# A change to a kernel

A Trainium2 kernel in raw Bass. Each change is traced through the code before it is run; then its result is given, and at the end why.

## The inputs

The reference program's inputs, by name, type and shape:

~~~text
x: float32 [64, 32, 512]
cond_128: float32 [64, 128]
fside_S_0: float32 [32]
L0_cond_W0: float32 [128, 128]
L0_cond_b0: float32 [128]
L0_cond_W1: float32 [128, 128]
L0_cond_b1: float32 [128]
L0_cond_W2: float32 [128, 8]
L0_cond_b2: float32 [8]
L0_cond_weight: float32 [8, 32, 32, 1]
L0_cond_bias_k: float32 [8, 32]
L0_ffn_W_gate: float16 [1792, 512]
L0_ffn_W_up: float16 [1792, 512]
L0_ffn_W_down: float16 [512, 1792]
L1_cond_weight: float32 [32, 8, 9]
L1_cond_c_weight: float32 [32, 128]
L1_ffn_W_base: float32 [512, 512]
L1_ffn_b_base: float32 [512]
L1_ffn_W_router: float32 [8, 512]
L1_ffn_A_stack: float32 [8, 16, 512]
L1_ffn_B_stack: float32 [8, 512, 16]
L2_cond_W0: float32 [128, 128]
L2_cond_b0: float32 [128]
L2_cond_W1: float32 [128, 128]
L2_cond_b1: float32 [128]
L2_cond_W2: float32 [128, 8]
L2_cond_b2: float32 [8]
L2_cond_weight: float32 [8, 32, 32, 1]
L2_cond_bias_k: float32 [8, 32]
L2_ffn_router_weight: float32 [64, 512]
L2_ffn_router_bias: float32 [64]
L2_ffn_expert_bias: float32 [64, 512]
L3_cond_W0: float32 [128, 128]
L3_cond_b0: float32 [128]
L3_cond_W1: float32 [128, 128]
L3_cond_b1: float32 [128]
L3_cond_W2: float32 [128, 8]
L3_cond_b2: float32 [8]
L3_cond_weight: float32 [8, 32, 32, 1]
L3_cond_bias_k: float32 [8, 32]
L3_ffn_weight: float32 [512, 512]
L3_ffn_bias: float32 [512]
L3_ffn_gate_w: float32 [8, 512]
L3_ffn_in_channel_scale: float32 [8, 512]
L3_ffn_out_channel_scale: float32 [8, 512]
~~~

## The kernel

This version passes the check below. Parts that the changes do not touch are left out, as marked.

~~~python
from contextlib import ExitStack
import concourse.bass as bass
from concourse import mybir
F32 = mybir.dt.float32
F32R = mybir.dt.float32r
ALU = mybir.AluOpType
ACT = mybir.ActivationFunctionType
AX = mybir.AxisListType.X
P = 128
D = 512
S = D // P
ROWS = 32
NB = 64
TB = P // ROWS
NT = NB // TB
GT = 4
G = NT // GT
GB = GT * TB
TOK = GT * P
K = 8
HID = 128
FF = 1792
M = FF // P
E1, RANK, TOP1 = 8, 16, 2
LORA_SCALE = 32.0 / RANK
AR = E1 * RANK + E1
E2 = 64
LOWEST = -3.0e38
E3 = 8
NPAD = 96
QUAD = 32
TAPS, PAD = 9, 4
CB = 3
DT, CG = 4, 8
Q = ROWS // CG
WIN = 64
ds = bass.ds
def build(nc, A, out):
    ctx = ExitStack()
    with ctx:
        def sb(name, shape, dt=F32):
            return ctx.enter_context(nc.sbuf_tensor(name, shape, dt))
        def sem(name):
            return ctx.enter_context(nc.semaphore(name))
        def views(t, *widths):
            at, out = 0, []
            for w in widths:
                out.append(t[:, at:at + w])
                at += w
            return out
# ... lines 51 to 53 left out
        with ExitStack() as first:
            cS = [first.enter_context(nc.sbuf_tensor(f"cS{n}", [P, GT, D], F32)) for n in range(2)]
        c_hi = sb("c_hi", [P, S, TOK], F32R)
        c_lo = sb("c_lo", [P, S, TOK], F32R)
        with ExitStack() as first:
            def sb0(name, dt):
                return first.enter_context(nc.sbuf_tensor(name, [P, 2, TOK], dt))
            silu, hff, h_hi, h_lo = sb0("silu", F32), sb0("hff", F32), sb0("h_hi", F32R), sb0("h_lo", F32R)
        with ExitStack() as first:
            cS += [first.enter_context(nc.sbuf_tensor(f"cS{n}", [P, GT, D], F32)) for n in (2, 3)]
# ... lines 64 to 71 left out
        with ExitStack() as early:
            pack_d = early.enter_context(nc.sbuf_tensor("pack_d", [P, 3 * HID + 3 * K], F32))
            h1 = early.enter_context(nc.sbuf_tensor("h1", [P, 3, NB], F32))
            h2 = early.enter_context(nc.sbuf_tensor("h2", [P, 3, NB], F32))
            att_m = early.enter_context(nc.sbuf_tensor("att_m", [NB, 3, NT * K], F32))
            strip2 = early.enter_context(nc.sbuf_tensor("strip2", [NB, TB, ROWS], F32))
            place2 = early.enter_context(nc.sbuf_tensor("place2", [NB, G, TB], F32))
            strip_sum = early.enter_context(nc.sbuf_tensor("strip_sum", [NB, 2, GT], F32))
            group_sum = early.enter_context(nc.sbuf_tensor("group_sum", [NB, 3, G], F32))
# ... lines 81 to 99 left out
        with ExitStack() as first:
            wl0 = first.enter_context(nc.sbuf_tensor("wl0", [P, M, 2 * S * P + D], F32R))
# ... lines 102 to 106 left out
        with ExitStack() as first:
            def sb1(name, shape):
                return first.enter_context(nc.sbuf_tensor(name, shape, F32))
# ... lines 110 to 134 left out
        y_dram = nc.dram_tensor("y_dram", (2, NB, ROWS * S, WIN), F32).ap()
        w_dram = nc.dram_tensor("w_dram", (ROWS, S, CB * P), F32).ap()
        x_dram = nc.dram_tensor("x_dram", (NB * ROWS, D), F32).ap()
        bias_dram = nc.dram_tensor("bias_dram", (NB, 4, ROWS), F32).ap()
        ps = ctx.enter_context(nc.psum_tensor("ps", [P, 8, 512], F32))
        def bank(i):
            return ps[:, i, :]
        def halves(g):
            return (c_hi_odd, c_lo_odd) if g % 2 else (c_hi, c_lo)
        halves_x = prod[:].rearrange("p j k o -> p (j k o)").rearrange("p (r h s c) -> p r h s c", r=2, h=2, s=S)
        blk_odd = prod[:].rearrange("p j k o -> p (j k o)")[:, 0:TOK].rearrange("p (j n) -> p j n", j=GT)
        bias_odd = prod[:].rearrange("p j k o -> p (j k o)")[:, TOK:2 * TOK]
        def bias_of(l, g):
            return bias_odd if l == 3 and g % 2 else bias_bc[:]
        def bias_ready(l, g):
            if l < 3:
                return s_bias_bc[l], 16 * (g + 1)
            return (s_bias3_odd if g % 2 else s_bias3_even), 16 * (g // 2 + 1)
        early_x = stg[:].rearrange("p q b n -> p (q b n)")
        def xT(g):
            if g < 2:
                return early_x[:, g * GT * D:(g + 1) * GT * D].rearrange("p (b n) -> p b n", b=TB)
            return xs[:] if g == 2 else osc[:]
        def blk_of(l, g):
            return blk_odd if l == 3 and g % 2 else blk
        exps3, shares3 = [bank(4)[:, n * P:n * P + GT * E3].rearrange("p (j e) -> p j e", e=E3) for n in (2, 3)]
        def cT3(g):
            return xs if g % 2 else cT
        terms = silu[:, 0]
        prod0 = hff[:].rearrange("p b (j k o) -> p (b j) k o", k=K, o=ROWS)
# ... lines 165 to 200 left out
        s_cond_mm = [sem(f"s_cond_mm{i}") for i in range(4)]
        s_cT = [sem(f"s_cT{i}") for i in range(4)]
        s_product = [sem(f"s_product{i}") for i in range(4)]
        s_x_new = [sem(f"s_x_new{i}") for i in range(4)]
        s_c_hi = sem("s_c_hi")
        s_c_lo_even = sem("s_c_lo_even")
        s_c_lo_odd = sem("s_c_lo_odd")
        s_gate = sem("s_gate")
        s_up = sem("s_up")
        s_silu = sem("s_silu")
        s_h = sem("s_h")
# ... lines 212 to 262 left out
        COND = {0: 0, 2: 1, 3: 2}
        UPPER = [4, 5, 6, 7]
# ... lines 265 to 267 left out
        def order2(g):
            return tuple((max(g - 1, 0) + n) % GT for n in range(GT))
        def base2(g):
            return GT if g == 0 else 0
        def experts_bank(g, j):
            return bank((5, 6, 7, g)[j])
        def cT2(g):
            return cS[G - 1] if g == 0 else cT
        HALVES = (slice(0, D // 2), slice(D // 2, D))
        STG = 16 * Q * DT
        WLOADS = 16 * 2 * CB * Q
        LOADS1 = 16 * 10
        @block.sync
        def _(sp):
# ... lines 282 to 287 left out
            def bias(l, g):
                if l == 3 and g == 0:
                    sp.wait_ge(s_cT[1], G * S)
                elif l == 3 and g == 1:
                    for r in range(2):
                        sp.wait_ge(s_y[r], 16 * 2 * G)
                elif l == 3:
                    sp.wait_ge(s_cT[3], (g - 1) * S)
                elif l > 0 or g > 0:
                    before, done = (l, g * S) if g else (l - 1, G * S)
                    sp.wait_ge(s_cT[before], done)
                src = bias_dram[g * GB:(g + 1) * GB, l, :].unsqueeze(0).broadcast_to([P, GB, ROWS])
                dst = bias_of(l, g).rearrange("p (b o) -> p b o", o=ROWS)
                sp.dma_start(dst, src).then_inc(bias_ready(l, g)[0], 16)
            def regroup(g):
                for r in range(2):
                    sp.wait_ge(s_y[r], 16 * 2 * (g + 1))
                if g:
                    sp.wait_ge(s_cond_mm[1], g * Q)
                for dt in range(DT):
                    at = 2 - (dt + 1) // 2
                    for q in range(Q):
                        src = y_dram[(dt + 1) % 2, g * GB:(g + 1) * GB, q * P // Q:(q + 1) * P // Q, :]
                        sp.dma_start(stg[dt * ROWS:(dt + 1) * ROWS, q, :, at:at + WIN],
                                     src.rearrange("b p c -> p b c")).then_inc(s_staged[1], 16)
            def put_back(g):
                for j in range(g * GT, (g + 1) * GT):
                    sp.wait_ge(s_parted, j + 1)
                    dst = y_dram[:, j * TB:(j + 1) * TB].rearrange("h b (c s) n -> (b c) h (s n)", s=S)
                    sp.dma_start(dst, halves_x[:, j % 2].rearrange("p h s c -> p h (s c)")).then_inc(s_y[j % 2], 16)
            def spill(g):
                sp.wait_ge(s_x_new[1], GT * (g + 1))
                dst = x_dram[g * TOK:(g + 1) * TOK].rearrange("(j p) n -> p j n", p=P)
                sp.dma_start(dst, x_all[:, g * GT:(g + 1) * GT, :]).then_inc(s_x_dram[g], 16)
            def fetch(g):
                sp.wait_ge(s_x_dram[g], 16)
                if g == 0:
                    sp.wait_ge(s_cond_mm[1], G * Q)
                if g == 2:
                    sp.wait_ge(s_cond_mm[0], G * S)
                for j in range(GT):
                    src = x_dram[(g * GT + j) * P:(g * GT + j + 1) * P].rearrange("(b i) n -> i b n", b=TB)
                    sp.dma_start(xT(g)[j * ROWS:(j + 1) * ROWS], src).then_inc(s_xT[g], 16)
# ... lines 331 to 352 left out
            bias(1, 0)
            sp.wait_ge(s_up, (G - 1) * M + 6)
            for n in range(4):
                at, h, to = n * ROWS, n // 2, n % 2
# ... lines 357 to 365 left out
            bias(1, 2)
            sp.wait_ge(s_up, G * M)
            for dst, src in ((eb2, "eb2"), (inc3, "inc3"), (outc3, "outc3"), (wsg, "wsg"),
                             (wr2, "wr2"), (wr3, "wr3")):
# ... lines 370 to 388 left out
                    if j < NT - 1:
                        sp.dma_start(od[:, j, :], x_all[:, j, :]).then_inc(s_out, 16)
            sp.dma_start(od[:, NT - 1, HALVES[0]], x_all[:, NT - 1, HALVES[0]]).then_inc(s_out, 16)
            sp.wait_ge(s_tail, 1)
            sp.dma_start(od[:, NT - 1, HALVES[1]], x_all[:, NT - 1, HALVES[1]]).then_inc(s_out, 16)
            sp.wait_ge(s_out, 16 * (NT + 1))
        @block.gpsimd
        def _(pool):
            pool.memset(wconv[:], 0.0).then_inc(s_wconv_zero, 1)
            def weights(m0, m1):
                for m in range(m0, m1):
                    pool.dma_start(wl0[:, m, :], A["wl0"][m]).then_inc(s_slice[m], 16)
            chain = [0]
            def step(ins):
                chain[0] += 1
                ins.then_inc(s_pool_step, 1)
                pool.wait_ge(s_pool_step, chain[0])
            def mix(i, q):
                a = att_bc[:, i, q * GT * K:(q + 1) * GT * K].rearrange("p (j k) -> p j k", k=K)
                step(pool.tensor_tensor(prod[:], a.unsqueeze(3).broadcast_to([P, GT, K, ROWS]),
                                        wk[:, i].unsqueeze(1).broadcast_to([P, GT, K, ROWS]), ALU.mult))
                for n in (4, 2):
                    step(pool.tensor_tensor(prod[:, :, 0:n], prod[:, :, 0:n], prod[:, :, n:2 * n], ALU.add))
                step(pool.tensor_tensor(agg[:, i, q * GT:(q + 1) * GT], prod[:, :, 0], prod[:, :, 1], ALU.add))
            def split_c(g):
                for s in (0, 2):
                    pool.wait_ge(s_c_hi, S * g + s + 1)
                    pool.tensor_tensor(c_lo[:, s], cT[:, s], c_hi[:, s].bitcast(F32), ALU.subtract).then_inc(s_c_lo_even, 1)
            def block_diagonal(l, g):
                if l == 3 and g > 0:
                    if g > 1:
                        pool.wait_ge(s_cond_mm[l], (g - 1) * S)
                elif not isinstance(g, int) or g > 0:
                    pool.wait_ge(s_cond_mm[l], g * S)
                elif l > 0:
                    pool.wait_ge(s_cond_mm[0], G * S)
                dst = blk_of(l, g)
                pool.tensor_tensor(dst[:].rearrange("p j (b o) -> p j b o", b=TB),
                                   agg[:, COND[l], ds(g * GT, GT)].unsqueeze(2).broadcast_to([P, GT, TB, ROWS]),
                                   bmask.unsqueeze(1).unsqueeze(3).broadcast_to([P, GT, TB, ROWS]),
                                   ALU.mult).then_inc(s_blk[l], 1)
            built = [0]
            def mask(o, a, b, op):
                built[0] += 1
                pool.tensor_tensor(o, a, b, op).then_inc(s_masks2, 1)
                pool.wait_ge(s_masks2, built[0])
            pool.wait_ge(s_pack_b, 16)
            member = jmask.rearrange("b (g r k) -> b g r k", g=G, k=K)[:, :, :, 0]
            slot = selrep.rearrange("b (c o) -> b c o", c=TB)[:, :, 0]
            mask(strip_sum[:, 0:2], member[:, 0:2], member[:, 2:4], ALU.add)
            two = [strip_sum[:, n].unsqueeze(2).broadcast_to([NB, GT, ROWS]) for n in range(2)]
            mask(strip2[:], two[0], two[1], ALU.add)
            rows = member.rearrange("b g r -> b r g")
            mask(group_sum[:, 0:2], rows[:, 0:2], rows[:, 2:4], ALU.add)
            mask(group_sum[:, 2], group_sum[:, 0], group_sum[:, 1], ALU.add)
            mask(place2[:], group_sum[:, 2].unsqueeze(2).broadcast_to([NB, G, TB]),
                 slot.unsqueeze(1).broadcast_to([NB, G, TB]), ALU.mult)
            pool.wait_ge(s_pack_d, 16)
            weights(0, 3)
            pool.wait_ge(s_pack_c, 16)
            pool.wait_ge(s_attT, 1)
            pool.tensor_tensor(terms.rearrange("p (b o) -> p b o", o=ROWS),
                               attT[:, 0, 0:GB].unsqueeze(2).broadcast_to([P, GB, ROWS]),
                               kbias[:, 0:ROWS].unsqueeze(1).broadcast_to([P, GB, ROWS]), ALU.mult).then_inc(s_terms, 1)
            split_c(0)
            weights(3, M)
            pool.wait_ge(s_att_bc, 2)
            for q in range(1, G):
                mix(0, q)
            for i in (1, 2):
                for q in range(G):
                    mix(i, q)
            for n, (dt, at) in enumerate(((0, 1), (DT - 1, WIN))):
                pool.memset(stg[dt * ROWS:(dt + 1) * ROWS, :, :, at:at + 1], 0.0).then_inc(s_pad, 1)
                pool.wait_ge(s_pad, n + 1)
            def part(g):
                pool.wait_ge(s_x_new[0], GT * (g + 1))
                for j in range(g * GT, (g + 1) * GT):
                    if j >= 2:
                        pool.wait_ge(s_y[j % 2], 16 * (j // 2))
                    pool.tensor_copy(halves_x[:, j % 2],
                                     x_all[:, j, :].rearrange("p (s c h) -> p h s c", s=S, h=2)).then_inc(s_parted, 1)
            for g in range(1, G):
                block_diagonal(0, g)
                split_c(g)
                part(g - 1)
            def base_bias(g):
                for j in range(g * GT, (g + 1) * GT):
                    pool.tensor_tensor(x_all[:, j, :], x_all[:, j, :], bbase[:], ALU.add).then_inc(s_base_bias, 1)
            pool.wait_ge(s_weights1, LOADS1)
            pool.wait_ge(s_parted, NT - GT)
            for g in range(G - 1):
                base_bias(g)
            block_diagonal(3, 0)
            part(G - 1)
            pool.wait_ge(s_parted, NT)
            base_bias(G - 1)
            pool.wait_ge(s_weights23, LOADS23)
            pool.wait_ge(s_w_hi, 3)
            half = P // 2
            pool.wait_ge(s_base_bias, NT)
            for n, (w, src) in enumerate(((in_w, inc3), (out_w, outc3))):
                pool.tensor_tensor(w[half:P], src[half:P], w[half:P].bitcast(F32), ALU.subtract).then_inc(s_w_lo, 1)
                pool.wait_ge(s_w_lo, n + 1)
            for r in range(2):
                pool.wait_ge(s_y[r], 16 * 2 * G)
            block_diagonal(3, 1)
            pool.wait_ge(s_hmT, G)
            pool.memset(rcat[:], 0.0).then_inc(s_rcat_zero, 1)
            def add_scaled(g):
                pool.wait_ge(s_x_new[2], GT * (g + 1))
                pool.wait_ge(s_cS_scaled, GT * (g + 1))
                pool.dma_start(x_all[:, g * GT:(g + 1) * GT, :], cS[g][:], accum_op=ALU.add).then_inc(s_cS_added[g], 16)
            for g in range(G):
                add_scaled(g)
            def split_x(g):
                hi, lo = halves(g)
                if g == 1:
                    pool.wait_ge(s_cS_added[3], 16)
                for s in (0, 2):
                    pool.wait_ge(s_scaled_hi, S * g + s + 1)
                    pool.tensor_tensor(lo[:, s], cT3(g)[:, s], hi[:, s].bitcast(F32), ALU.subtract).then_inc(s_scaled_lo_even, 1)
            def bias_3(g):
                pool.wait_ge(s_cond_mm[3], S * (g + 1))
                pool.dma_start(x_all[:, g * GT:(g + 1) * GT, :], A["bias3"].unsqueeze(1).broadcast_to([P, GT, D]),
                               accum_op=ALU.add).then_inc(s_bias3[g], 16)
            def finish_3(g, js):
                pool.wait_ge(s_bias3[g], 16)
                for j in js:
                    pool.wait_ge(s_rescaled, g * GT + j + 1)
                    xg = x_all[:, g * GT + j, :]
                    pool.tensor_tensor(xg, xg, t1[:, j], ALU.add).then_inc(s_x_new[3], 1)
            bias_3(0)
            block_diagonal(3, 2)
            split_x(0)
            bias_3(1)
            block_diagonal(3, 3)
            for g in range(G - 1):
                finish_3(g, range(GT - 1))
                split_x(g + 1)
                finish_3(g, [GT - 1])
                if g + 2 < G:
                    bias_3(g + 2)
            finish_3(G - 1, range(GT - 1))
            pool.wait_ge(s_rescaled, NT)
            n = HALVES[0]
            pool.tensor_tensor(x_all[:, NT - 1, n], x_all[:, NT - 1, n], t1[:, GT - 1, n], ALU.add).then_inc(s_x_new[3], 1)
        @block.tensor
        def _(pe):
            def mm(o, l, r, start=True, stop=True):
                return pe.matmul(o, l, r, start=start, stop=stop)
            def cols(j):
                return slice(j * P, (j + 1) * P)
            pe.wait_ge(s_pack_a, 16)
            for i in range(3):
                mm(bank(i)[:, 0:NB], net_w0[:, i * HID:(i + 1) * HID], condT).then_inc(s_mlp, 1)
            pe.wait_ge(s_pack_d, 16)
            for i in range(3):
                pe.wait_ge(s_gelu, i + 1)
                mm(bank(3 + i)[:, 0:NB], net_w1[:, i * HID:(i + 1) * HID], h1[:, i]).then_inc(s_mlp, 1)
            for i in range(3):
                pe.wait_ge(s_gelu, 3 + i + 1)
                mm(bank(6)[0:NB, i * K:(i + 1) * K], h2[:, i], net_w2[:, i * K:(i + 1) * K]).then_inc(s_mlp, 1)
            pe.wait_ge(s_set, 2)
            for n in range(5):
                mm(bank(7)[:, 0:P], ones[:], ones[:])
            pe.wait_ge(s_att, 7)
            mm(bank(3)[:, 0:NT * K], selrep, att_m[:, 0]).then_inc(s_att_spread, 1)
            pe.wait_ge(s_pack_c, 16)
            pe.transpose(bank(0)[:, 0:NB], att_m[:, 0], ident[0:NB, 0:NB]).then_inc(s_att_turned, 1)
            pe.wait_ge(s_att, 9)
            mm(bank(2)[:, 0:NT * K], strip2[:].rearrange("b c o -> b (c o)"), att_m[:, 1])
            mm(bank(2)[:, NT * K:2 * NT * K], selrep, att_m[:, 2]).then_inc(s_att_spread, 1)
            for i in (1, 2):
                ins = pe.transpose(bank(1)[:, (i - 1) * NB:i * NB], att_m[:, i], ident[0:NB, 0:NB])
            ins.then_inc(s_att_turned, 1)
            pe.wait_ge(s_terms, 1)
            mm(bank(0), ones[:], terms).then_inc(s_bias0, 1)
            def nothing():
                pass
            def cond_chunk(l, g, s, b):
                for j in range(GT):
                    x = x_all[:, g * GT + j, cols(s)] if l == 3 else xs[:, j, cols(s)]
                    ins = mm(bank(b)[:, cols(j)], x, blk_of(l, g)[:, j])
                ins.then_inc(s_cond_mm[l], 1)
            def cond(l, g, banks, before):
                if l == 3:
                    pe.wait_ge(s_cS_added[g], 16)
                else:
                    pe.wait_ge(s_staged[l], 16 * (g + 1))
                pe.wait_ge(s_blk[l], g + 1)
                for s, b in enumerate(banks):
                    before[s]()
                    cond_chunk(l, g, s, b)
            def gate_up(g, m):
                n = g * M + m
                pe.wait_ge(s_slice[m], 16)
                if m >= 2:
                    pe.wait_ge(s_h, n - 1)
                b = 4 + 2 * (m % 2)
                for u, done in ((0, s_gate), (1, s_up)):
                    passes = [(c, s) for s in range(S) for c in (c_hi, c_lo)]
                    arriving = m == 0 and u == 0
                    if arriving:
                        passes = [(c, s) for c in (c_hi, c_lo) for s in range(S)]
                    for c, s in passes:
                        if arriving and c is c_hi:
                            pe.wait_ge(s_c_hi, S * g + s + 1)
                        if arriving and c is c_lo:
                            pe.wait_ge(s_c_lo_odd if s % 2 else s_c_lo_even, 2 * g + s // 2 + 1)
                        first, last = s == 0 and c is c_hi, s == S - 1 and c is c_lo
                        ins = mm(bank(b + u), wl0[:, m, cols(u * S + s)], c[:, s], first, last)
                    ins.then_inc(done, 1)
            def down(g, m):
                pe.wait_ge(s_h_lo, g * M + m + 1)
                w = wl0[:, m, 2 * S * P:2 * S * P + D]
                for j in range(GT):
                    mm(bank(j), h_hi[:, m % 2, cols(j)], w, start=m == 0, stop=False)
                    ins = mm(bank(j), h_lo[:, m % 2, cols(j)], w, start=False, stop=m == M - 1)
                    if m == M - 1:
                        ins.then_inc(s_product[0], 1)
            def conv(g, q):
                if q == 0:
                    pe.wait_ge(s_staged[1], STG * (g + 1))
                for h in range(2):
                    ins = mm(bank(4 + q)[h * WIN:(h + 1) * WIN].rearrange("p (b a) -> p b a", a=ROWS),
                             wconv[:, q].rearrange("p t r o -> p (t r o)"),
                             stg[:, q, :, 1 + h * ROWS:1 + (h + 1) * ROWS])
                ins.then_inc(s_cond_mm[1], 1)
            def layer0(g, more):
                for m in range(M):
                    gate_up(g, m)
                    if m >= 1 and (more or m < M - 1):
                        down(g, m - 1)
                pe.wait_ge(s_h, g * M + M - 1)
                if more:
                    cond(0, g + 1, UPPER, [nothing, nothing, lambda: pe.wait_ge(s_h, g * M + M), nothing])
                else:
                    pe.wait_ge(s_wconv, WLOADS)
                    conv(0, 0)
                    conv(0, 1)
                    down(g, M - 2)
                    pe.wait_ge(s_h, g * M + M)
                    conv(0, 2)
                    conv(0, 3)
                down(g, M - 1)
            pe.wait_ge(s_staged[0], 16)
            for ready, js in ((s_blk_half, (0, 1)), (s_blk[0], (2, 3))):
                pe.wait_ge(ready, 1)
                for s in range(S):
                    for j in js:
                        ins = mm(bank(4 + s)[:, cols(j)], xs[:, j, cols(s)], blk[:, j])
                    if 3 in js:
                        ins.then_inc(s_cond_mm[0], 1)
            pe.wait_ge(s_attT, 2)
            for l, i in COND.items():
                mm(bank(1)[0:NB, l * ROWS:(l + 1) * ROWS], attT[:, i], kbias[:, i * ROWS:(i + 1) * ROWS])
            mm(bank(1)[0:NB, ROWS:2 * ROWS], condT, cwT)
            for b in range(TB):
                ins = mm(bank(1)[b * ROWS:(b + 1) * ROWS, P:P + NT], kbias[:, COND[2] * ROWS:(COND[2] + 1) * ROWS],
                         attT[:, COND[2]].rearrange("p (t b) -> p b t", b=TB)[:, b])
            ins.then_inc(s_bias_mm, 1)
            with pe.Fori(0, G - 1) as g:
                layer0(g, True)
            layer0(G - 1, False)
            def lora_a_router(g):
                pe.wait_ge(s_weights1, LOADS1)
                pe.wait_ge(s_cT[1], GT * g + GT)
                for j in range(GT):
                    for s in range(S):
                        ins = mm(bank(4 + j)[:, 0:AR], cT[:, s, cols(j)], war[:, s], s == 0, s == S - 1)
                ins.then_inc(s_lora_a, 1)
            def base(g, js, chunks=range(S)):
                for j in js:
                    for s in chunks:
                        mm(bank(j), cT[:, s, cols(j)], wbase[:, s], s == 0, False)
            def turn_hm(g, b):
                for j in range(GT):
                    ins = pe.transpose(bank(b)[:, cols(j)], hm[:, j], ident)
                ins.then_inc(s_hm_turned, 1)
            def lora_b(g):
                pe.wait_ge(s_hmT, g + 1)
                for j in range(GT):
                    mm(bank(j), hmT[:, cols(j)], wlb[:], False, True).then_inc(s_product[1], 1)
            def layer1(g):
                base(g, range(GT))
                pe.wait_ge(s_hm, g + 1)
                for q in range(Q - 1):
                    conv(g + 1, q)
                pe.wait_ge(s_turned1, Q * (g + 1) + 1)
                turn_hm(g, 4)
                conv(g + 1, Q - 1)
                lora_b(g)
                lora_a_router(g + 1)
                pe.wait_ge(s_x_new[1], GT * (g + 1))
            def mix_rows(g, places):
                for n in places:
                    j = order2(g)[n]
                    at = slice(j * ROWS, (j + 1) * ROWS)
                    if g == 1:
                        pe.wait_ge(s_x_new[1], GT * (G - 1) + j + 1)
                    if g >= 2 and n == GT - 1:
                        pe.wait_ge(s_x_new[2], GT * (g - 1))
                    for b in range(TB):
                        ins = mm(bank(base2(g) + j)[b * ROWS:(b + 1) * ROWS], agg[at, 1, g * GT + b], xT(g)[at, b])
                    ins.then_inc(s_cond_mm[2], 1)
            def turn_c(g, places=range(GT)):
                for n in places:
                    j = order2(g)[n]
                    pe.wait_ge(s_cS, GT * g + n + 1)
                    for s in range(S):
                        ins = pe.transpose(bank(base2(g) + j)[:, cols(s)], cS[g][:, j, cols(s)], ident)
                    ins.then_inc(s_c_turned, 1)
            def router2(g):
                pe.wait_ge(s_cT[2], GT * (g + 1))
                for s in range(S):
                    c = cT2(g)[:, s].rearrange("p (a h n) -> p h a n", a=2, h=2)
                    for h in range(2):
                        ins = mm(bank(4)[h * E2:(h + 1) * E2, 0:2 * P], wr2[:, s, 0:E2], c[:, h], s == 0, s == S - 1)
                ins.then_inc(s_router2, 1)
            def turn_logits2(g):
                pe.wait_ge(s_lgT2, g + 1)
                for a in range(2):
                    ins = pe.transpose(bank(4)[:, (2 + a) * P:(3 + a) * P], lgT2[:, cols(a)], ident)
                ins.then_inc(s_logits2, 1)
            def turn_weights(g):
                pe.wait_ge(s_wcat, g + 1)
                for a in range(2):
                    ins = pe.transpose(bank(4)[:, cols(a)], wcat[:, 2 * a:2 * a + 2].rearrange("p j e -> p (j e)"), ident)
                ins.then_inc(s_wcat_turned, 1)
            def experts2(g, a):
                pe.wait_ge(s_wT2, g + 1)
                for h in range(2):
                    e = slice(h * E2, (h + 1) * E2)
                    mm(experts_bank(g, 2 * a + h), wT2[e, cols(a)], eb2[e]).then_inc(s_product[2], 1)
            def last1(g):
                base(g, (0, 1))
                pe.wait_ge(s_hm, g + 1)
                turn_hm(g, 3)
                pe.wait_ge(s_xT[0], 16 * GT)
                pe.wait_ge(s_pool_step, MIXED2)
                mix_rows(0, range(GT))
                base(g, (2,))
                turn_c(0)
                pe.wait_ge(s_hmT, g + 1)
                base(g, (3,), (0, 1))
                pe.wait_ge(s_weights23, LOADS23)
                router2(0)
                base(g, (3,), (2,))
                turn_logits2(0)
                base(g, (3,), (3,))
                lora_b(g)
                turn_weights(0)
                pe.wait_ge(s_xT[1], 16 * GT)
                mix_rows(1, (0, 1))
                experts2(0, 0)
                mix_rows(1, (2, 3))
                turn_c(1)
            def layer2(g):
                if g:
                    turn_c(g + 1, (0, 1))
                    pe.wait_ge(s_x_new[2], GT * g)
                    mm(bank(7), ones[:], eb2[:])
                    turn_c(g + 1, (2, 3))
                    turn_weights(g)
                    experts2(g, 0)
                pe.wait_ge(s_cT[2], GT * (g + 1) + 1)
                experts2(g, 1)
                router2(g + 1)
                if g + 2 < G:
                    pe.wait_ge(s_xT[g + 2], 16 * GT)
                    mix_rows(g + 2, (0, 1, 2))
                turn_logits2(g + 1)
                if g + 2 < G:
                    mix_rows(g + 2, (3,))
            def last2(g):
                pe.wait_ge(s_cS_added[0], 16)
                pe.wait_ge(s_blk[3], 1)
                for s in ORDER3:
                    if s == ORDER3[-1]:
                        pe.wait_ge(s_x_new[2], GT * g)
                    cond_chunk(3, 0, s, s)
                turn_weights(g)
                experts2(g, 0)
                pe.wait_ge(s_cT[3], 1)
                experts2(g, 1)
                router3(0)
            def router3(g):
                pe.wait_ge(s_cT[3], S * (g + 1))
                for s in range(S):
                    for j in range(GT):
                        ins = mm(bank(4)[j * QUAD:(j + 1) * QUAD, 0:P], wr3[:, s, 0:QUAD], cT3(g)[:, s, cols(j)],
                                 s == 0, s == S - 1)
                ins.then_inc(s_router3, 1)
            def turn_logits3(g):
                pe.wait_ge(s_lgT3, g + 1)
                pe.transpose(bank(4)[:, P:2 * P], lgT, ident).then_inc(s_logits3, 1)
            def sign_product(g, j, chunks=range(S)):
                hi, lo = halves(g)
                if chunks[0] == 0:
                    pe.wait_ge(s_osc, GT * g + j + 1)
                passes = [(part, s) for s in chunks for part in (hi, lo)]
                if j == 0:
                    passes = [(part, s) for part in (hi, lo) for s in chunks]
                for part, s in passes:
                    if j == 0 and part is hi:
                        pe.wait_ge(s_scaled_hi, S * g + s + 1)
                    if j == 0 and part is lo:
                        pe.wait_ge(s_scaled_lo_odd if s % 2 else s_scaled_lo_even, 2 * g + s // 2 + 1)
                    first, last = s == 0 and part is hi, s == S - 1 and part is lo
                    ins = mm(bank(j), part[:, s, cols(j)], sgn[:, s], first, last)
                if last:
                    ins.then_inc(s_product[3], 1)
            def turn_routing(g):
                pe.wait_ge(s_rcat, g + 1)
                for j in range(GT):
                    ins = pe.transpose(bank(5)[:, cols(j)], rcat[:, j], ident)
                ins.then_inc(s_rcat_turned, 1)
            def in_scales(g):
                pe.wait_ge(s_wT3, g + 1)
                for s in range(S):
                    mm(bank(4 + s), in_w[:, cols(s)], wT[:]).then_inc(s_in_scale, 1)
            def out_scales(g, js=range(GT)):
                for j in js:
                    if g == 0:
                        pe.wait_ge(s_cT[3], S + j + 1)
                    if g:
                        pe.wait_ge(s_rescaled, GT * (g - 1) + j + 1)
                    mm(bank(j), wT[:, cols(j)], out_w[:]).then_inc(s_out_scale, 1)
            def cond3(g, second):
                free = [(lambda s=s: pe.wait_ge(s_scaled, S * (g - 1) + s + 1)) for s in range(S)]
                cond(3, g, UPPER, [free[0], lambda: (second(), free[1]()), free[2], free[3]])
# ... lines 821 to 845 left out
            for g in range(G - 1):
# ... lines 847 to 859 left out
                if g + 2 < G:
                    cond3(g + 2, lambda: out_scales(g + 1, (3,)))
                else:
                    sign_product(g + 1, 0)
                    out_scales(g + 1, (3,))
# ... lines 865 to 867 left out
            for h, n in enumerate(HALVES):
                for s in range(S):
                    for part in halves(G - 1):
                        ins = mm(bank(GT - 1 + h)[:, n], part[:, s, cols(GT - 1)], sgn[:, s, n],
                                 s == 0 and part is halves(G - 1)[0], s == S - 1 and part is halves(G - 1)[1])
                ins.then_inc(s_product[3], 1)
        @block.scalar
        def _(act):
            def copy(o, i):
                return act.activation(o, i, ACT.Copy)
# ... lines 878 to 898 left out
            def split_c(g):
                for s in range(S):
                    act.wait_ge(s_cT[0], S * g + s + 1)
                    copy(c_hi[:, s], cT[:, s]).then_inc(s_c_hi, 1)
            def layer0(g, more):
                for m in range(M):
                    n = g * M + m
                    act.wait_ge(s_gate, n + 1)
                    act.activation(silu[:, m % 2], bank(4 + 2 * (m % 2)), ACT.Silu).then_inc(s_silu, 1)
                    act.wait_ge(s_h, n + 1)
                    copy(h_hi[:, m % 2], hff[:, m % 2]).then_inc(s_h_hi, 1)
                if more:
                    split_c(g + 1)
# ... lines 912 to 918 left out
            def exp(s_ready, s_done, g, width):
                act.wait_ge(s_ready, g + 1)
                act.activation(ex[:, :, 0:width], lg[:, :, 0:width], ACT.Exp).then_inc(s_done, 1)
            for g in range(G):
                exp(s_shifted1, s_exp1, g, E1)
                act.wait_ge(s_hm_turned, g + 1)
                copy(hmT[:], bank(4 if g < G - 1 else 3)).then_inc(s_hmT, 1)
                if g == 2:
                    act.wait_ge(s_weights23, LOADS23)
# ... lines 928 to 931 left out
            def rows_out(g, places):
                for n in places:
                    j = order2(g)[n]
                    act.wait_ge(s_cond_mm[2], GT * g + n + 1)
                    act.activation(cS[g][:, j], bank(base2(g) + j), ACT.Identity,
                                   bias=biasN[:, g * GT + j:g * GT + j + 1]).then_inc(s_cS, 1)
# ... lines 938 to 957 left out
            for g in range(G):
# ... lines 959 to 964 left out
                def high(n):
                    act.wait_ge(s_scaled, S * g + n + 1)
                    if g == 1 and n == 0:
                        act.wait_ge(s_cS_added[2], 16)
                    copy(halves(g)[0][:, n], cT3(g)[:, n]).then_inc(s_scaled_hi, 1)
                def out_scale(j):
                    act.wait_ge(s_out_scale, GT * g + j + 1)
                    copy(osc[:, j], bank(j)).then_inc(s_osc, 1)
# ... lines 973 to 983 left out
        def _(dve):
            def tt(o, a, b, op):
                return dve.tensor_tensor(o, a, b, op)
# ... lines 987 to 1012 left out
            for n in range(2):
# ... lines 1014 to 1022 left out
                tt(blk[:, js].rearrange("p j (b o) -> p j b o", b=TB), agg[:, 0, js].unsqueeze(2).broadcast_to(half),
                   bmask.unsqueeze(1).unsqueeze(3).broadcast_to(half), ALU.mult).then_inc(s_blk_half if n == 0 else s_blk[0], 1)
            def cond(l, g, banks):
                dve.wait_ge(*bias_ready(l, g))
                for s in range(S):
                    dve.wait_ge(s_cond_mm[l], S * g + s + 1)
                    tt(cT[:, s], bank(banks[s]), bias_bc[:], ALU.add).then_inc(s_cT[l], 1)
            def cond1(g):
                def turn(q):
                    dve.wait_ge(s_cond_mm[1], Q * g + q + 1)
                    if q >= 2:
                        dve.wait_ge(s_cT[1], Q * g + q - 1)
                    dve.transpose(tr[:, q % 2], bank(4 + q)).then_inc(s_turned1, 1)
                def add(q):
                    dve.wait_ge(s_turned1, Q * g + q + 1)
                    t = tr[:, q % 2].rearrange("p (b s o) -> p s b o", s=S, o=CG)
                    v = bias_bc[:].rearrange("p (b o) -> p b o", o=ROWS)[:, :, q * CG:(q + 1) * CG]
                    o = cT[:].rearrange("p s (b o) -> p s b o", o=ROWS)[:, :, :, q * CG:(q + 1) * CG]
                    tt(o, t, v.unsqueeze(1).broadcast_to([P, S, GB, CG]), ALU.add).then_inc(s_cT[1], 1)
                dve.wait_ge(s_bias_bc[1], 16 * (g + 1))
                for two in ((0, 1), (2, 3)):
# ... lines 1044 to 1047 left out
            def residual(l, g, js=range(GT)):
                for j in js:
                    dve.wait_ge(s_product[l], GT * g + j + 1)
                    xt = x_all[:, ds(g * GT + j, 1), :]
                    tt(xt, xt, bank(j).unsqueeze(1), ALU.add).then_inc(s_x_new[l], 1)
            def split_c(g):
                for s in (1, 3):
                    dve.wait_ge(s_c_hi, S * g + s + 1)
                    tt(c_lo[:, s], cT[:, s], c_hi[:, s].bitcast(F32), ALU.subtract).then_inc(s_c_lo_odd, 1)
            def layer0(g, more):
                for m in range(M):
                    n = g * M + m
                    dve.wait_ge(s_silu, n + 1)
                    dve.wait_ge(s_up, n + 1)
                    tt(hff[:, m % 2], silu[:, m % 2], bank(5 + 2 * (m % 2)), ALU.mult).then_inc(s_h, 1)
                    dve.wait_ge(s_h_hi, n + 1)
                    tt(h_lo[:, m % 2], hff[:, m % 2], h_hi[:, m % 2].bitcast(F32), ALU.subtract).then_inc(s_h_lo, 1)
                if more:
                    cond(0, g + 1, UPPER)
                    split_c(g + 1)
                else:
                    cond1(0)
                dve.wait_ge(s_x, 16)
# ... lines 1071 to 1078 left out
            def bc(v, n):
                return v.unsqueeze(2).broadcast_to([P, GT, n])
            def alone():
                dve.memset(scrap[:], 0.0)
            def linker(base, per, g):
                n = [0]
                def link(ins, apart=False):
                    n[0] += 1
                    ins.then_inc(s_dve_step, 1)
                    dve.wait_ge(s_dve_step, base + per * g + n[0])
                    if apart:
                        alone()
                link.count = n
                return link
# ... lines 1093 to 1127 left out
            def store_c(g):
                for n, j in enumerate(order2(g)):
                    dve.wait_ge(s_c_turned, GT * g + n + 1)
                    dve.tensor_copy(cT2(g)[:, :, j * P:(j + 1) * P],
                                    bank(base2(g) + j).rearrange("p (s n) -> p s n", s=S)).then_inc(s_cT[2], 1)
            route1(G - 1)
            store_c(0)
# ... lines 1135 to 1157 left out
            def final2(g):
                for j in range(GT):
                    dve.wait_ge(s_product[2], GT * g + j + 1)
                    xt = x_all[:, g * GT + j, :]
                    dve.scalar_tensor_tensor(xt, experts_bank(g, j), stat[:, 2, j:j + 1], xt, ALU.mult,
                                             ALU.add).then_inc(s_x_new[2], 1)
            def cond3(g, chunks):
                dve.wait_ge(*bias_ready(3, g))
                for n, (s, b) in enumerate(chunks):
                    dve.wait_ge(s_cond_mm[3], S * g + n + 1)
                    tt(cT3(g)[:, s], bank(b), bias_of(3, g), ALU.add).then_inc(s_cT[3], 1)
            for g in range(G):
                route2(g)
# ... lines 1171 to 1173 left out
                if g + 1 < G:
                    store_c(g + 1)
                else:
                    cond3(0, [(s, s) for s in ORDER3])
                final2(g)
# ... lines 1179 to 1197 left out
            def scale_in(g, chunks):
                for s in chunks:
                    dve.wait_ge(s_in_scale, S * g + s + 1)
                    tt(cT3(g)[:, s], cT3(g)[:, s], bank(4 + s), ALU.mult).then_inc(s_scaled, 1)
            def split_x(g, s):
                hi, lo = halves(g)
                if g == 1:
                    dve.wait_ge(s_cS_added[3], 16)
                dve.wait_ge(s_scaled_hi, S * g + s + 1)
                tt(lo[:, s], cT3(g)[:, s], hi[:, s].bitcast(F32), ALU.subtract).then_inc(s_scaled_lo_odd, 1)
            def scale_out(g, js):
                for j in js:
                    dve.wait_ge(s_product[3], GT * g + j + 1)
                    if g:
                        dve.wait_ge(s_x_new[3], GT * (g - 1) + j + 1)
                    tt(t1[:, j], osc[:, j], bank(j), ALU.mult).then_inc(s_rescaled, 1)
# ... lines 1214 to 1241 left out
def kernel(**inputs):
# ... lines 1243 to 1245 left out
    v = {n: np.asarray(a) for n, a in inputs.items()}
    def cols(a):
        return a.reshape(*a.shape[:-1], P, S).swapaxes(-1, -2).reshape(a.shape)
    def rows(a):
        return a.reshape(P, S, a.shape[-1])
    def everywhere(a):
        return np.broadcast_to(a, (P, *a.shape))
    conds = ("L0_cond_", "L2_cond_", "L3_cond_")
    def nets(what):
        return [v[c + what] for c in conds]
    def padded(a, n):
        o = np.zeros((*a.shape[:-1], n), a.dtype)
        o[..., :a.shape[-1]] = a
        return o
    b2 = np.broadcast_to(np.concatenate([v[c + "b2"] for c in conds]), (NB, 3 * K))
    wk = np.stack([np.tile(v[c + "weight"][..., 0].transpose(2, 0, 1), (TB, 1, 1)) for c in conds], 1)
    kbias = np.stack([np.tile(v[c + "bias_k"], (NT, 1)) for c in conds], 1)
# ... lines 1263 to 1276 left out
    def four(a):
        o = np.zeros((4, P // 4, a.shape[1]), a.dtype)
        o[:, :a.shape[0]] = a
        return o.reshape(P, -1)
    gu = np.stack([v["L0_ffn_W_gate"], v["L0_ffn_W_up"]])
    gu = gu.reshape(2, M, P, P, S).transpose(1, 3, 0, 4, 2).reshape(M, P, 2 * S * P)
    dn = cols(np.ascontiguousarray(v["L0_ffn_W_down"].T)).reshape(M, P, D)
    def beside(*parts):
        return np.concatenate([a.reshape(a.shape[0], -1) for a in parts], 1)
    a_r = np.concatenate([v["L1_ffn_A_stack"].reshape(E1 * RANK, D), v["L1_ffn_W_router"]])
    host = {
        "x": cols(v["x"].reshape(NB * ROWS, D)),
        "pack_a": beside(v["cond_128"].T, *nets("W0"), *nets("b0"), *nets("b1")),
        "pack_d": beside(*nets("W1"), *nets("W2")),
        "pack_b": beside(b2, selrep, jmask, np.broadcast_to(v["fside_S_0"], (NB, ROWS))),
        "pack_c": beside(wk, kbias, bmask, np.eye(P, dtype=np.float32), v["L1_cond_c_weight"].T),
        "bbase": everywhere(cols(v["L1_ffn_b_base"])), "wl0": np.concatenate([gu, dn], 2),
        "wconv": wconv.reshape(P, CB, P), "wbase": cols(rows(v["L1_ffn_W_base"].T)), "war": rows(a_r.T),
        "wlb": cols(v["L1_ffn_B_stack"].transpose(0, 2, 1).reshape(E1 * RANK, D)),
        "wr2": padded(rows(v["L2_ffn_router_weight"].T), NPAD), "rb2": everywhere(v["L2_ffn_router_bias"]),
        "eb2": np.tile(cols(v["L2_ffn_expert_bias"]), (2, 1)),
        "wr3": padded(rows(v["L3_ffn_gate_w"].T), NPAD),
        "wsg": cols(rows(v["L3_ffn_weight"].T)), "bias3": everywhere(cols(v["L3_ffn_bias"])),
        "inc3": four(cols(v["L3_ffn_in_channel_scale"])), "outc3": four(cols(v["L3_ffn_out_channel_scale"])),
    }
    nc = bacc.Bacc("TRN2", target_bir_lowering=False, num_devices=1)
    arrays, aps = {}, {}
    for name, a in host.items():
        a = np.ascontiguousarray(a)
        arrays["in_" + name] = a
        aps[name] = nc.dram_tensor("in_" + name, a.shape, mybir.dt.from_np(a.dtype), kind="ExternalInput").ap()
    out = nc.dram_tensor("out_x", (NB * ROWS, D), F32, kind="ExternalOutput").ap()
# ... lines 1309 to 1313 left out
~~~

## The check

Each version is built for the chip and then run in the instruction-level simulator with its race detector on. The run must end, and the outputs must be finite and agree with the reference within bounds. A version can fail by a data race, a semaphore race, a deadlock, NaN or inf, wrong values, a read of memory that it has not written, or a refusal by the build. The simulator fills memory that was never written with NaN and refuses most reads of bytes that still belong to an earlier tile. The race detector takes semaphore waits and drains, with what follows from them, as order. Queue order serves between TensorE's matmuls and transposes, except in the row-tile case below; on another engine it does not order a compute instruction's write after an earlier compute instruction's read, whatever the distance. It also counts as data races, when nothing orders them, two engines on one PSUM bank and 32-partition quadrant, reads included; two matmuls from different row tiles of one tiling mode into one bank and quadrant; and two Pool instructions in which different Q7 cores both read or both write the same 16 partitions, the cores being counted from each operand's start partition. A wait on an engine's compute instruction covers its earlier compute instructions. Most reads of SBUF or PSUM bytes last written under another tensor's name are refused, padding included.

## Change 1, to the kernel above

~~~diff
--- before.py
+++ after.py
@@ -586,19 +586,25 @@
                 if m >= 2:
                     pe.wait_ge(s_h, n - 1)
                 b = 4 + 2 * (m % 2)
-                for u, done in ((0, s_gate), (1, s_up)):
-                    passes = [(c, s) for s in range(S) for c in (c_hi, c_lo)]
-                    arriving = m == 0 and u == 0
-                    if arriving:
-                        passes = [(c, s) for c in (c_hi, c_lo) for s in range(S)]
-                    for c, s in passes:
-                        if arriving and c is c_hi:
-                            pe.wait_ge(s_c_hi, S * g + s + 1)
-                        if arriving and c is c_lo:
-                            pe.wait_ge(s_c_lo_odd if s % 2 else s_c_lo_even, 2 * g + s // 2 + 1)
-                        first, last = s == 0 and c is c_hi, s == S - 1 and c is c_lo
-                        ins = mm(bank(b + u), wl0[:, m, cols(u * S + s)], c[:, s], first, last)
-                    ins.then_inc(done, 1)
+                def product(u, c, s):
+                    first, last = s == 0 and c is c_hi, s == S - 1 and c is c_lo
+                    ins = mm(bank(b + u), wl0[:, m, cols(u * S + s)], c[:, s], first, last)
+                    if last:
+                        ins.then_inc((s_gate, s_up)[u], 1)
+                if m == 0:
+                    for s in range(S):
+                        pe.wait_ge(s_c_hi, S * g + s + 1)
+                        product(0, c_hi, s)
+                        product(1, c_hi, s)
+                    for s in range(S):
+                        pe.wait_ge(s_c_lo_odd if s % 2 else s_c_lo_even, 2 * g + s // 2 + 1)
+                        product(0, c_lo, s)
+                        product(1, c_lo, s)
+                    return
+                for u in range(2):
+                    for s in range(S):
+                        product(u, c_hi, s)
+                        product(u, c_lo, s)
             def down(g, m):
                 pe.wait_ge(s_h_lo, g * M + m + 1)
                 w = wl0[:, m, 2 * S * P:2 * S * P + D]
~~~

### Trace

1. The diff has one hunk, in `gate_up`.
 - It removes the `for u, done` loop with its `passes` and `arriving` logic, including the waits on `s_c_hi`, `s_c_lo_even` and `s_c_lo_odd`.
 - It adds `product(u, c, s)`, one matmul into `bank(b + u)` from `wl0` and `c_hi` or `c_lo`. On the last one it increments `s_gate` or `s_up`.
 - It adds the `m == 0` branch, which interleaves u=0 (bank 4) and u=1 (bank 5) for each chunk, then returns.
 - It adds the `m > 0` branch, with the order u, s, hi/lo.

2. Flags and counts. For each u, `first` is true at s=0 with `c_hi`, and `last` is true at s=3 with `c_lo`. With m=0 the issue order is (0,hi,0), (1,hi,0), (0,hi,1), (1,hi,1) up to (1,hi,3), then (0,lo,0) to (1,lo,3). Each bank gets exactly one start matmul, issued first in that bank, and one stop matmul, issued last. The two open groups lie in banks 4 and 5. The Trainium skill's PSUM page says a starting matmul clears only the written bits of its own 2 KiB bank, so neither group disturbs the other. Each u increments its semaphore once per m, so `s_gate` and `s_up` still reach n + 1. The counts agree.

3. The m > 0 branch. At m=1, b=6: the order is (0,hi,0), (0,lo,0), (0,hi,1) and so on, then u=1. That is the old non-arriving order. At m=2, b=4 and `s_h` >= n - 1 has been waited. With n = 2 that is 1, so DVE's product of m=0 has read bank 5. At m=13, b=6 and the wait covers m=11. Nothing moved here.

4. Names and operands. `product` closes over `b`, `m` and `g`, and is called within the same invocation. `c is c_hi` compares the same Python objects as before. `wl0[:, 0, cols(S + s)]` is the up weight of slice 0, under `pe.wait_ge(s_slice[m], 16)`. Operands keep their shapes, and each output is a full bank of 512 fp32. A `return` inside the traced body of `Fori` only ends a Python call.

5. Do the u=1 matmuls read `c_hi` or `c_lo` too early? (1,hi,s) follows `s_c_hi` >= 4g + s + 1, which ACT gives after copying chunk s. (1,lo,s) follows the even or odd wait at 2g + s//2 + 1: s=0 gives even 2g+1, s=1 odd 2g+1, s=2 even 2g+2, s=3 odd 2g+2. Pool does s in (0, 2) and DVE s in (1, 3), so each threshold names the right chunk. The reads are ordered.

6. When may bank 5 be overwritten at m=0? Its earlier users for group g+1 come from `layer0(g, True)`. The PE queue runs `cond(0, g + 1, UPPER, ...)`, whose chunk s writes `bank(UPPER[s])`: chunk 0 bank 4, chunk 1 bank 5, chunk 2 bank 6, chunk 3 bank 7. Then comes `down(g, M-1)`, then `gate_up(g+1, 0)`. The readers of those banks are on DVE: `tt(cT[:, s], bank(banks[s]), bias_bc[:], ALU.add).then_inc(s_cT[l], 1)`. So chunk 1 reads bank 5 and carries `s_cT[0]` to 4(g+1) + 2.

7. Take g=0, moving to group 1. DVE chunk 0 reads bank 4 and raises `s_cT[0]` to 5. ACT's `split_c(1)` waits for `S * g + s + 1` = 5, copies `c_hi[:, 0]` and raises `s_c_hi` to 5. PE in `gate_up(1, 0)` waits for `s_c_hi` >= 5. It issues (0,hi,0) into bank 4, whose DVE read is done, then immediately `product(1, c_hi, 0)` into bank 5 with start set.

8. Is DVE's read of bank 5 for chunk 1 ordered before that write? The chain to PE is `s_cT[0]` = 5, then `s_c_hi` = 5, and it covers only DVE chunk 0. Chunk 1 ends at `s_cT[0]` = 6, which ACT waits for only before its second copy, giving `s_c_hi` = 6. PE's wait for 6 stands after the first bank 5 write in queue order. The chain does not include the read.

9. Could another wait close it?
 - `down(0, M-1)` waits on `s_h_lo` >= 14. DVE issues that h_lo before `cond(0, g + 1, UPPER)`, so it says nothing of chunk 1.
 - `s_slice[0]` is a DMA wait met long before.
 - The m=0 call skips the `s_h` wait, and `s_h` would concern the earlier products anyway.
 - `cond` on PE waits before writing its banks, not after they are read.
 None covers DVE's chunk 1 read.

10. What the old code had. All of u=0 came first, with waits up to `s_c_hi` >= 4g + 4 and all four low parts. By then ACT had passed `s_cT[0]` >= 4g + 4, so all of banks 4 to 7 had been read before bank 5 was touched. The interleave removes exactly that cover for the first bank 5 matmul. The later ones, (1,hi,1) onward, follow `s_c_hi` >= 4g + 2 and are covered.

11. Overlap in time. After DVE chunk 0, DVE starts chunk 1 while ACT copies 512 elements; the two run side by side. If the ACT copy and semaphore hops, and PE's `down(g, M-1)`, end before DVE finishes, the matmul hits the bank during the read. Otherwise it lands just after, still unordered. The PSUM page requires guarding by bank and quadrant, and the detector goes by semaphore order, so timing does not rescue it. If the matmul did win, `cT` chunk 1 could also take wrong data.

12. Middle and last trips: g=1 to 2 gives thresholds 9 against 10, and g=2 to 3 gives 13 against 14. The same gap appears in each. For group 0 the DVE lines that read banks 4 to 7 are partly left out, so no finding rests on them.

13. Deadlock: PE waits on `s_c_hi` and the low parts, produced by ACT, Pool and DVE from `s_cT`. None of these waits on `s_gate` or `s_up` of the same group first. DVE's `split_c(g + 1)` precedes its next `s_silu` wait, and ACT's `split_c(g + 1)` precedes its `s_gate` wait. No cycle arises.

14. Weighing: flags, counts, operands and progress hold. The unordered pair is DVE's chunk 1 read of bank 5 in `cond(0, g + 1, UPPER)` against PE's `product(1, c_hi, 0)` write. It exists on every schedule and recurs for groups 1 to 3. Wrong values are possible only if the matmul overtakes the read, so they rank behind. The forecast is a data race on PSUM bank 5.

Verdict before the run: it fails with a data race (chance of passing: 4 in 100).

### Result

The version failed with a data race.

~~~text
PsumBankConflict: PSUM bank conflict (core 0): PE WRITE(ps) and the earlier DVE READ(ps) both use PSUM bank 5, partitions 0-31, and nothing orders them: the earlier instruction is DVE instruction #19 and engine PE is only synchronized with DVE instructions through #18.
Prior Instruction I-2750 : DVE TensorTensor wait:S[s_cond_mm0]>=2 out=[dt.float32@cT_set+512:[[2048, 128], [1, 512]]] in=[dt.float32@ps_set+2560:[[4096, 128], [1, 512]], dt.float32@bias_bc_set:[[512, 128], [1, 512]]] op=AluOpType.add  update:S[s_cT0]++1
Current Instruction I-680 :  PE Matmult out=[dt.float32@ps_set+2560:[[4096, 128], [1, 512]]] in=[dt.float32r@c_hi_set:[[2048, 128], [1, 512]], dt.float32r@wl0_set+512:[[21504, 128], [1, 128]]] start_tensor_calc=True stop_tensor_calc=False tile_size=(128, 128) tile_position=(0, 0) 
~~~

## Trying a fix

Steps 8 and 10 found it. I-2750, waiting for `s_cond_mm0` at 2, is group 0's chunk 1 read of bank 5, DVE #19; PE is synchronized through #18. I-680 is `product(1, c_hi, 0)`. It needs `s_cT[0]` at `S * g + 2`, after bank 4's first matmul.

~~~diff
--- before.py
+++ after.py
@@ -596,4 +596,6 @@
                         pe.wait_ge(s_c_hi, S * g + s + 1)
                         product(0, c_hi, s)
+                        if s == 0:
+                            pe.wait_ge(s_cT[0], S * g + 2)
                         product(1, c_hi, s)
                     for s in range(S):
~~~

The new wait counts the DVE addition that reads bank 5, so every group's first up matmul follows it. Later chunk additions increment `s_cT[0]` in order and need nothing from these matmuls, so no cycle or semaphore race should arise. Banks 6 and 7 are touched only after all chunks. The remaining risk is the left-out group 0 code, though the message shows its count. A pass is likely. Chance of passing: 93 in 100.

The patched version passed the check.

The run confirms that a wait on `s_cT[0]` closes the pair in every group and exposes no second fault. It settles nothing about the chip. The patch cures the fault at the one first up product that lacked cover, and the interleave stays. Placing the wait after bank 4's first matmul is a choice; correctness only asks that it precede `product(1, c_hi, 0)`. The forecast left group 0's code open, and the simulator ran that code too.

## Why change 1 failed

The Trainium skill's PSUM page decides the case: a TensorE write and a VectorE read on one bank and quadrant must not overlap, so they need a semaphore between them. The old order protected bank 5 because all of u=0 came first, and its wait for `s_c_hi` >= 4g + 4 implied four finished adds. On a chip, overlap raises `PSUM_COLLISION` and can corrupt the read. Whether this timing overlaps there is not run.

The trace in hindsight. The forecast was right and for the right cause. Steps 7, 8 and 10 decided it, and they hold. Step 12 left group 0 aside because its DVE lines are partly left out; the message shows the pair met first there, with thresholds 1 against 2, the same gap as 5 against 6. The result settles that doubt. Steps 2 to 5 and 13 are consistent with the patched version, which keeps the same product order and only adds a wait. Step 11's account of how the two overlap in time is an estimate, not run. The wrong values ranked behind were not reported; they would come from the same pair, which the repair orders.

To carry over. When matmuls into a second PSUM bank are moved ahead of waits that used to precede them, recompute which reads of that bank the remaining waits imply; a semaphore for one chunk's operand need not cover the next chunk's read of the output bank.
